# Top-32 attention with relative bias plus three-layer feed-forward, residual sum

A Trainium2 kernel in raw Bass, and a series of changes to it. Each change is traced through the code, then its result is given.

`setup` builds the bias bands, turned weights and masks; `project` normalises x, writes q, k and x as three bf16 parts and stores x plus the output bias in `out`. `attend` runs `NQ` quads of four heads, each in 32 tiles of 128 query rows, with quad 0 unrolled and the others in a `Fori`; its stages lag one another by a few tiles. Per tile the tensor engine forms scores in `ps_s` and transposes weights into `ps_t`; once in four tiles it sums heads in `ps_o`, and in three of four it does a slice of a feed-forward unit in `ps_f`, nine units per quad. The scalar engine empties PSUM, the vector engine selects the top 32, gpsimd splits the feed-forward results and adds into `acc`, and the sync engine moves data. In its block only counting semaphores order the engines, with slots chosen by tile, unit or quad number.

## The inputs

The reference program's inputs, by name, type and shape:

~~~text
L0_attn_x: float32 [8, 1024, 256]
L0_attn_Wq: float32 [256, 256]
L0_attn_bq: float32 [256]
L0_attn_Wk: float32 [256, 256]
L0_attn_bk: float32 [256]
L0_attn_Wv: float32 [256, 256]
L0_attn_bv: float32 [256]
L0_attn_Wo: float32 [256, 256]
L0_attn_bo: float32 [256]
L0_attn_head_gates: float32 [16]
L0_attn_rel_bias: float32 [255, 16]
L0_ffn_k0: bool [512, 1024]
L0_ffn_k1: bool [1024, 1024]
L0_ffn_k2: bool [1024, 256]
L0_ffn_s0: float32 []
L0_ffn_s1: float32 []
L0_ffn_s2: float32 []
~~~

## The kernel

This version passes the check below. Parts that the changes do not touch are left out, as marked.

~~~python
from contextlib import ExitStack
import concourse.bass as bass
from concourse import mybir
F32 = mybir.dt.float32
BF16 = mybir.dt.bfloat16
U8 = mybir.dt.uint8
ALU = mybir.AluOpType
ACT = mybir.ActivationFunctionType
P = 128
H, D = 16, 16
TOPK = 32
MAXPOS = 128
EPS = 1e-5
NEG = -3.0e38
CHUNKS = 24
HQ = 4
PD = 32
BAND = 5
QROWS = 96
PAIRS = [(0, 0), (0, 1), (1, 0), (1, 1), (0, 2), (2, 0)]
def holder(tick):
    def hold(eng, sem, value):
        eng.wait_ge(sem, value)
        if not isinstance(value, int):
            eng.sem_inc(tick, 1)
    return hold
def attention_ffn_kernel(nc, x, Wq, bq, Wk, bk, Wv, bv, Wo, bo, gates, rel, k0, k1, k2, s0, s1, s2, out):
    B, T, C = x.shape
    F0, F1 = k0.shape[1], k1.shape[1]
    KB = T // P
    NCH = B * 2
    CH = T // 2
    CT = CH // P
    CK = C // P
    QUADS = H // HQ
    TILES = KB * HQ
    BW = BAND * P
    FV = T // 2 + 2 * P
    assert CK == 2 and H * D == C and F0 == 1024 and F1 == 1024
    fvec = nc.dram_tensor("fvec", [H, FV], F32).ap()
    toep = nc.dram_tensor("toep", [H, P, 3 * BW], BF16).ap()
    q_parts = nc.dram_tensor("q_parts", [B, 3, C, T], BF16).ap()
    k_parts = nc.dram_tensor("k_parts", [B, 3, C, T], BF16).ap()
    v_pad = nc.dram_tensor("v_pad", [B, P, H, KB, PD], F32).ap()
    far_q = nc.dram_tensor("far_q", [3, KB, H, T], BF16).ap()
    block_of_key = nc.dram_tensor("block_of_key", [KB, T], BF16).ap()
    x_parts = nc.dram_tensor("x_parts", [B, P, CK, 3, T], BF16).ap()
    nc.disable_value_cache = True
    with ExitStack() as whole:
        def tensors(ctx):
            return (lambda n, s, d=F32: ctx.enter_context(nc.sbuf_tensor(n, s, d)),
                    lambda n, s, d=F32: ctx.enter_context(nc.psum_tensor(n, s, d)),
                    lambda n: ctx.enter_context(nc.semaphore(n)))
# ... lines 54 to 73 left out
def setup(nc, makers, g):
# ... lines 75 to 80 left out
    C, T, KB, CK, QUADS, BW, FV = (g[n] for n in ("C", "T", "KB", "CK", "QUADS", "BW", "FV"))
    NR = 2 * MAXPOS - 1
# ... lines 83 to 116 left out
    LOADS = 15 * 16
    with nc.Block() as block:
        @block.sync
        def _(sp):
            with nc.allow_non_contiguous_dma("short vectors"):
# ... lines 122 to 126 left out
                for dst, src in ((kb0, k0), (kb1, k1), (kb2, k2)):
                    sp.dma_start(dst[:, :, :], src.rearrange("(k p) n -> p k n", p=P)).then_inc(loaded, 16)
                for n, b in enumerate((bq, bk)):
                    sp.dma_start(bqk[:, n, :], b.rearrange("(m p) -> p m", p=P)).then_inc(loaded, 16)
# ... lines 131 to 133 left out
                for n, s in enumerate((s0, s1, s2)):
                    sp.dma_start(scales[:, n:n + 1], s.partition_broadcast(P)).then_inc(loaded, 16)
            sp.wait_ge(table_done, 1)
            sp.dma_start(fvec, fv[:, :]).then_inc(table_out, 16)
            sp.wait_ge(table_out, 16)
            for n in range(H // 4):
                if n:
                    sp.wait_ge(band_done, n)
                for h in range(4 * n, 4 * n + 4):
                    src = bass.AP(tensor=fvec.tensor, offset=h * FV, ap=[[1, P], [1, BW]])
                    sp.dma_start(t_f[:, h % 4, :], src).then_inc(band_in, 16)
                sp.wait_ge(band_done, n + 1)
                sp.dma_start(toep[4 * n:4 * n + 4].rearrange("h p c -> p h c"),
# ... lines 147 to 155 left out
        def _(pool):
            def link(ins, count=[0]):
                count[0] += 1
                ins.then_inc(pool_step, 1)
                pool.wait_ge(pool_step, count[0])
            link(pool.memset(ident[:, :], 0.0))
            pool.affine_select(out=ident[:, :], in_=ident[:, :], compare_op=ALU.not_equal, fill=1.0,
                               base=0, pattern=[[-1, P]], channel_multiplier=1).then_inc(ident_done, 1)
            link(pool.memset(flip[:, :], 0.0))
            pool.affine_select(out=flip[:, :], in_=flip[:, :], compare_op=ALU.not_equal, fill=1.0,
                               base=1 - P, pattern=[[1, P]], channel_multiplier=1)
            link(pool.memset(onehot[:, :, :], 1.0))
            pool.affine_select(out=onehot[:, :, :], in_=onehot[:, :, :], compare_op=ALU.is_equal, fill=0.0,
                               base=0, pattern=[[-1, KB], [0, P]], channel_multiplier=1).then_inc(ident_done, 1)
            link(pool.memset(m_lo[:, :], 1.0))
            link(pool.memset(m_hi[:, :], 1.0))
            link(pool.affine_select(out=m_lo[:, :], in_=m_lo[:, :], compare_op=ALU.is_ge, fill=0.0,
                                    base=-4, pattern=[[1, KB]], channel_multiplier=-1))
            pool.affine_select(out=m_hi[:, :], in_=m_hi[:, :], compare_op=ALU.is_ge, fill=0.0,
                               base=-2, pattern=[[-1, KB]], channel_multiplier=1).then_inc(ident_done, 1)
        @block.vector
        def _(dve):
            def link(ins, count=[0]):
                count[0] += 1
                ins.then_inc(dve_step, 1)
                dve.wait_ge(dve_step, count[0])
            def parts(dst, src):
                link(dve.tensor_copy(dst(0), src))
                link(dve.tensor_tensor(src, src, dst(0), ALU.subtract))
# ... lines 185 to 206 left out
            for n in range(H // 4):
                dve.wait_ge(band_in, 64 * (n + 1))
                if n:
                    dve.wait_ge(band_out, 16 * n)
                parts(lambda s: t_part[:, :, s, :], t_f[:, :, :]).then_inc(band_done, 1)
            dve.wait_ge(ident_done, 3)
            lo = far[:, 0, :].unsqueeze(2).broadcast_to([KB, H, KB])
# ... lines 214 to 225 left out
        def _(pe):
            pe.wait_ge(loaded, LOADS)
            pe.wait_ge(ident_done, 1)
            for w in range(3):
                for kk in range(CK):
                    for o in range(CK):
                        last = pe.transpose(ps_w[:, w, kk, o * P:(o + 1) * P],
                                            w_nat[:, w, o, kk * P:(kk + 1) * P], ident[:, :])
            last.then_inc(turned, 1)
            pe.wait_ge(wo_ready, CK)
            for q in range(QUADS):
                for o in range(CK):
                    last = pe.transpose(ps_o[:, q, o * P:(o + 1) * P],
                                        wo_pad[:, o, q * HQ:(q + 1) * HQ, :].rearrange("p h d -> p (h d)"),
                                        ident[:, :])
            last.then_inc(turned, 1)
        @block.scalar
        def _(act):
            act.wait_ge(turned, 1)
            for w in range(3):
                act.activation(wT[:, w, :, :], ps_w[:, w, :, :], ACT.Copy)
            act.wait_ge(turned, 2)
            for q in range(QUADS):
                act.activation(woT[:, q, :], ps_o[:, q, :], ACT.Copy)
def project(nc, makers, g):
# ... lines 251 to 253 left out
    C, CK, CT, CH, NCH = (g[n] for n in ("C", "CK", "CT", "CH", "NCH"))
    QK = 2 * CK
    NP = CK + QK
# ... lines 257 to 292 left out
    DVE_STEPS = CT + CT + 5 + 1
# ... lines 294 to 298 left out
    with nc.Block() as block:
        @block.sync
        def _(sp):
            def load_x(c):
                sp.dma_start(xt[:, :, :], x[c // 2].rearrange("(h t p) e -> h p t e", p=P, h=2)[c % 2])\
                  .then_inc(x_in, 16)
            def body(c, first, last):
                sp.wait_ge(xbo_ready, c + 2)
                sp.dma_start(out[c // 2].rearrange("(h t p) e -> h p t e", p=P, h=2)[c % 2], xbo[:, :, :])\
                  .then_inc(res_out, 16)
                if not last:
                    sp.wait_ge(x_used, 2 * (c + 1))
                    load_x(c + 1)
                for n in range(NP):
                    sp.wait_ge(parts_ready, c * NP + n + 1)
                    if n < CK:
                        dst = x_parts[c // 2].rearrange("p k s (h t) -> h k p s t", h=2)[c % 2, n]
                    else:
                        dst = (q_parts if n < 2 * CK else k_parts)[c // 2].rearrange(
                            "s (m p) (h t) -> h m p s t", p=P, h=2)[c % 2, n % CK]
                    sp.dma_start(dst, part[:, n % 2, :, :]).then_inc(parts_out[n % 2], 16)
                sp.wait_ge(slim_taken, (c + 1) * CT)
                sp.dma_start(v_pad[c // 2].rearrange("p h (f k) d -> f p h (k d)", f=2)[c % 2],
                             vt[:, :, :, :].rearrange("p h k d -> p h (k d)")).then_inc(v_out, 16)
            load_x(0)
            chunks(sp, body)
            for n in range(2):
                sp.wait_ge(parts_out[n], 16 * NCH * NP // 2)
            sp.wait_ge(v_out, 16 * NCH)
            sp.wait_ge(res_out, 16 * NCH)
        @block.gpsimd
        def _(pool):
            pool.memset(vt[:, :, :, :], 0.0).then_inc(xbo_ready, 1)
            def add_bias(c):
                hold(pool, x_in, 16 * (c + 1))
                pool.tensor_tensor(xbo[:, :, :], xt[:, :, :],
                                   boB[:, :].unsqueeze(1).broadcast_to([P, CT, C]), ALU.add)\
                    .then_inc(xbo_ready, 1)
                hold(pool, xbo_ready, c + 2)
                pool.sem_inc(x_used, 1)
            def body(c, first, last):
                for n in range(NP):
                    if n < CK:
                        hold(pool, xnT_ready, CK * c + n + 1)
                        src = xnT[:, n, :]
                    else:
                        hold(pool, wide_taken, c * QK + n - CK + 1)
                        src = piece[:, n % 2, :]
                    if not (first and n < 2):
                        hold(pool, parts_out[n % 2], 16 * (c * (NP // 2) + n // 2))
                    dst = part[:, n % 2, :, :]
                    for s in range(3):
                        pool.tensor_copy(dst[:, s, :], src).then_inc(parts_ready if s == 2 else pool_step, 1)
                        if s < 2:
                            pool.wait_ge(pool_step, 2 * s + 1)
                            pool.tensor_tensor(left[:, s, :], src, dst[:, s, :], ALU.subtract)\
                                .then_inc(pool_step, 1)
                            src = left[:, s, :]
                            pool.wait_ge(pool_step, 2 * s + 2)
                            if s == 1:
                                pool.sem_inc(pool_step, -4)
                if not last:
                    hold(pool, res_out, 16 * (c + 1))
                    add_bias(c + 1)
            add_bias(0)
            chunks(pool, body)
        @block.vector
        def _(dve):
            def norm(c):
# ... lines 368 to 374 left out
                hold(dve, dve_step, base + 2 * CT)
                dve.tensor_scalar(var[:, :], mv[:, :, 1], EPS, None, ALU.add).then_inc(var_ready, 1)
                hold(dve, std_ready, c + 1)
                dve.reciprocal(rstd[:, :], std[:, :]).then_inc(dve_step, 1)
                hold(dve, dve_step, base + 2 * CT + 1)
                dve.tensor_tensor(newt[:, :], rstd[:, :], rstd[:, :], ALU.mult).then_inc(dve_step, 1)
                hold(dve, dve_step, base + 2 * CT + 2)
                dve.tensor_tensor(newt[:, :], newt[:, :], var[:, :], ALU.mult).then_inc(dve_step, 1)
                hold(dve, dve_step, base + 2 * CT + 3)
                dve.tensor_scalar(newt[:, :], newt[:, :], -0.5, 1.5, ALU.mult, ALU.add).then_inc(dve_step, 1)
                hold(dve, dve_step, base + 2 * CT + 4)
                dve.tensor_tensor(rstd[:, :], rstd[:, :], newt[:, :], ALU.mult).then_inc(dve_step, 1)
                hold(dve, dve_step, base + 2 * CT + 5)
                for t in range(CT):
# ... lines 389 to 395 left out
            def body(c, first, last):
                if not first:
                    hold(dve, v_out, 16 * c)
                for t in range(CT):
                    hold(dve, slim_ready, c * CT + t + 1)
                    dve.tensor_tensor(vt[:, :, t, 0:D],
                                      ps_slim[:, t % 2, 0:C].rearrange("p (h d) -> p h d", d=D),
                                      bvB[:, :].rearrange("p (h d) -> p h d", d=D), ALU.add)\
                       .then_inc(slim_taken, 1)
                if not last:
                    hold(dve, x_turned, c + 1)
                    norm(c + 1)
# ... lines 408 to 411 left out
        def _(act):
            def root(c):
                act.wait_ge(var_ready, c + 1)
                act.activation(std[:, :], var[:, :], ACT.Sqrt).then_inc(std_ready, 1)
            def body(c, first, last):
                act.wait_ge(x_turned, c + 1)
                if not first:
                    act.wait_ge(parts_ready, (c - 1) * NP + CK)
                for kk in range(CK):
                    act.activation(xnT[:, kk, :], ps_x[:, kk, :], ACT.Copy).then_inc(xnT_ready, 1)
                for u in range(QK):
                    act.wait_ge(wide_ready, c * QK + u + 1)
                    if not (first and u < 2):
                        act.wait_ge(parts_ready, c * NP + CK + u - 1 if u >= 2 else c * NP - 1 + u)
                    w, m = u // CK, u % CK
                    act.activation(piece[:, u % 2, :], ps_wide[:, u % 2, :], ACT.Identity,
                                   bias=bqk[:, w, m:m + 1], scale=D ** -0.5 if w == 0 else 1.0)\
                       .then_inc(wide_taken, 1)
                if not last:
                    root(c + 1)
            root(0)
            chunks(act, body)
        @block.tensor
        def _(pe):
            def body(c, first, last):
                pe.wait_ge(xn_ready, c + 1)
                if not first:
                    pe.wait_ge(xnT_ready, CK * c)
                for kk in range(CK):
                    for t in range(CT):
                        tr = pe.transpose(ps_x[:, kk, t * P:(t + 1) * P], xn[:, t, kk * P:(kk + 1) * P],
                                          ident[:, :])
                tr.then_inc(x_turned, 1)
                pe.wait_ge(xnT_ready, CK * (c + 1))
                def wide(u, k, lhs, rhs):
                    if not (first and u < 2):
                        pe.wait_ge(wide_taken, c * QK + u - 1)
                    for n in range(k):
                        mm = pe.matmul(ps_wide[:, u % 2, :], lhs(n), rhs(n), start=(n == 0), stop=(n == k - 1))
                    mm.then_inc(wide_ready, 1)
                def slim(u, k, lhs, rhs):
                    if not (first and u < 2):
                        pe.wait_ge(slim_taken, c * CT + u - 1)
                    for n in range(k):
                        mm = pe.matmul(ps_slim[:, u % 2, 0:C], lhs(n), rhs(n), start=(n == 0), stop=(n == k - 1))
                    mm.then_inc(slim_ready, 1)
                for u in range(QK):
                    w, m = u // CK, u % CK
                    wide(u, CK, lambda n: wT[:, w, n, m * P:(m + 1) * P], lambda n: xnT[:, n, :])
                for t in range(CT):
                    slim(t, CK, lambda n: xnT[:, n, t * P:(t + 1) * P], lambda n: wT[:, 2, n, :])
            chunks(pe, body)
def attend(nc, makers, g):
# ... lines 465 to 469 left out
    B, T, C, KB, QUADS, TILES, BW = (g[n] for n in ("B", "T", "C", "KB", "QUADS", "TILES", "BW"))
    NQ = B * QUADS
    NT = NQ * TILES
    FT = T // QUADS
    MT = w1.shape[1]
    UNITS = MT // 2 * 2 + 1
    HU = UNITS - 1
    MMS = 12
    K_ROWS = QROWS + 3 * KB
    PV_LAG, OUT_LAG = 9, 11
    PE_PV, PE_OUT = 10, 12
# ... lines 481 to 484 left out
    s_sb = sb("s_sb", [P, 4, T])
    work = sb("work", [P, T])
    cand = sb("cand", [P, 4, 8 * (CHUNKS + 1)])
    rest = sb("rest", [P, 8 + 3 * CHUNKS])
    eighth = sb("eighth", [P, CHUNKS])
    unseen = sb("unseen", [P, 2])
    hides = sb("hides", [P, 2])
    hidden_sb = sb("hidden_sb", [1, 4])
    ones = sb("ones", [P, 1])
    e_sb = sb("e_sb", [P, 4, T])
    pT = sb("pT", [P, 2, HQ, KB, P])
    top = sb("top", [P, 4, TOPK])
    neg_max = sb("neg_max", [P, 4])
    den = sb("den", [P, 2, HQ])
    rden = sb("rden", [P, 2, HQ])
    rwide = sb("rwide", [P, HQ, PD])
    oT = sb("oT", [P, P])
    rT = sb("rT", [P, P])
    attnT = sb("attnT", [P, 2, P])
    y = sb("y", [P, 2, C])
    acc = sb("acc", [P, 2, KB, C])
    ps_s = psum("ps_s", [P, 2, T])
    ps_t = psum("ps_t", [P, 2, 512])
    ps_o = psum("ps_o2", [P, 512])
    ps_f = psum("ps_f", [P, 2, FT])
    flag = ps_o[0:1, 0:1]
    yc = 2 * P
    xp = sb("xp", [P, C // P, 3, FT], BF16)
    h0 = sb("h0", [P, MT, 3, FT], BF16)
    h1 = sb("h1", [P, MT, 3, FT], BF16)
    hf = sb("hf", [P, 2, 2, FT])
    qk_in = sem("qk_in")
    band_in = sem("band_in2")
    xp_in = sem("xp_in")
    ffn_ready = sem("ffn_ready")
    ffn_taken = sem("ffn_taken")
    split_step = sem("split_step")
    h_ready = sem("h_ready")
    acc_f = sem("acc_f")
    v_in = sem("v_in")
    once_in = sem("once_in")
    acc_in = sem("acc_in")
    out_sent = sem("out_sent")
    s_ready = sem("s_ready")
# ... lines 529 to 532 left out
    hides_ready = sem("hides_ready")
    hidden_ready = sem("hidden_ready")
    hidden_in = sem("hidden_in")
    ones_ready = sem("ones_ready")
    max_ready = sem("max_ready")
    neg_ready = sem("neg_ready")
    e_ready = sem("e_ready")
    p_ready = sem("p_ready")
    p_turned = sem("p_turned")
    pT_ready = sem("pT_ready")
    rden_ready = sem("rden_ready")
    rwide_ready = sem("rwide_ready")
    pv_ready = sem("pv_ready")
    pv_taken = sem("pv_taken")
    attn_ready = sem("attn_ready")
    y_ready = sem("y_ready")
    y_taken = sem("y_taken")
    acc_y = sem("acc_y")
    hold = holder(sem("tick2"))
    QK_IN = 16 * (2 * len(PAIRS) + 1)
    def ffn_slot(i):
        if i % HQ == PE_PV % HQ:
            return None
        f = i // HQ * (HQ - 1) + (i % HQ if i % HQ < PE_PV % HQ else i % HQ - 1)
        if f < MT // 2:
            return f, 0, True
        f -= MT // 2
        return MT // 2 + f // 4, f % 4, f % 4 == 3
    def quads(eng, body, lag):
        for i in range(TILES):
            body(0, i, True)
        with eng.Fori(1, NQ) as q:
            for i in range(TILES):
                body(q, i, False)
        if lag:
            for i in range(lag):
                body(NQ, i, False)
    with nc.Block() as block:
        @block.sync
        def _(sp):
            def load_qk(b, hq, slot):
                h = HQ * hq
                for r, (a, c) in enumerate(PAIRS):
                    for dst, src, s in ((q_sb, q_parts, a), (k_sb, k_parts, c)):
                        sp.dma_start(dst[D * r:D * (r + 1), slot, :, :],
                                     src[b, s, h * D:(h + HQ) * D, :].rearrange("(j d) t -> d j t", d=D))\
                          .then_inc(qk_in, 16)
                sp.dma_start(q_sb[QROWS:K_ROWS, slot, :, :],
                             far_q[:, :, h:h + HQ, :].rearrange("s r j t -> (s r) j t")).then_inc(qk_in, 16)
            def load_band(hq):
                sp.dma_start(band[:, :, :, :].rearrange("p j s c -> p j (s c)"),
                             toep[HQ * hq:HQ * (hq + 1)].rearrange("h p c -> p h c")).then_inc(band_in, 16)
            def load_xp(b, hq):
                sp.dma_start(xp[:, :, :, :], x_parts[b, :, :, :, FT * hq:FT * (hq + 1)]).then_inc(xp_in, 16)
# ... lines 587 to 590 left out
            def load_acc(b, slot):
                sp.dma_start(acc[:, slot, :, :], out[b].rearrange("(t p) e -> p t e", p=P)).then_inc(acc_in, 16)
            def store_acc(n, b, slot):
                hold(sp, acc_y, KB * (n + 1))
                hold(sp, acc_f, n + 1)
                sp.dma_start(out[b].rearrange("(t p) e -> p t e", p=P), acc[:, slot, :, :]).then_inc(out_sent, 16)
                hold(sp, out_sent, 16 * (n + 1))
            load_band(0)
# ... lines 599 to 605 left out
            def quad(hq, b, new_heads, last_of_heads):
                n = hq * B + b
                first, last = hq == 0 and new_heads, hq == QUADS - 1 and last_of_heads
                nb, nh, slot = (0, hq + 1, B % 2) if last_of_heads else (b + 1, hq, (b + 1) % 2)
                if not first:
                    hold(sp, s_ready, n * TILES)
                    if new_heads:
                        load_band(hq)
                if not last:
                    hold(sp, qk_in, QK_IN * (n + 1))
                    load_qk(nb, nh, slot)
                    hold(sp, ffn_ready, n * UNITS + MT // 2)
                    load_xp(nb, nh)
                if not first:
                    hold(sp, pv_ready, n * KB)
                    load_v(b, hq)
                    store_acc(n - 1, B - 1 if new_heads else b - 1, (b + 1) % 2)
                if not last:
                    hold(sp, acc_in, 16 * (n + 1))
                    load_acc(nb, slot)
            for hq in range(QUADS):
                quad(hq, 0, True, False)
                with sp.Fori(1, B - 1) as b:
                    quad(hq, b, False, False)
                quad(hq, B - 1, False, True)
            store_acc(NQ - 1, B - 1, (NQ - 1) % 2)
        @block.tensor
        def _(pe):
            def scores(q, i):
                qi, j, slot = i // HQ, i % HQ, q % 2
                t = q * TILES + i
                ps = ps_s[:, i % 2, :]
                near = range(max(qi - 3, 0), min(qi + 2, KB))
                for half in range(2):
                    blocks = [k for k in near if k // 4 == half]
                    mm = pe.matmul(ps[:, half * 512:(half + 1) * 512],
                                   q_sb[0:K_ROWS, slot, j, qi * P:(qi + 1) * P],
                                   k_sb[0:K_ROWS, slot, j, half * 512:(half + 1) * 512],
                                   start=True, stop=not blocks)
                    for s in range(3 if blocks else 0):
                        c = (blocks[0] - qi + 3) * P
                        w = len(blocks) * P
                        mm = pe.matmul(ps[:, blocks[0] * P:blocks[0] * P + w], flip[:, :],
                                       band[:, j, s, c:c + w], start=False, stop=(s == 2))
                mm.then_inc(s_ready, 1)
            def feed_forward(q, first, unit, quarter, last):
                if quarter == 0 and not (first and unit == 0):
                    pe.wait_ge(ffn_taken, q * UNITS + unit)
                if unit == 0:
                    pe.wait_ge(xp_in, 16 * (q + 1))
                ks = range(C // P) if unit < MT // 2 else (2 * quarter, 2 * quarter + 1)
                if unit == MT // 2:
                    pe.wait_ge(h_ready, q * HU + quarter + 1)
                if unit == HU:
                    pe.wait_ge(h_ready, q * HU + MT // 2 + quarter + 1)
                for k in ks:
                    for s in range(3):
                        for u in range(2):
                            if unit < MT // 2:
                                m = 2 * unit + u
                                lhs, rhs = w0[:, k, m * P:(m + 1) * P], xp[:, k, s, :]
                            elif unit < HU:
                                m = 2 * (unit - MT // 2) + u
                                lhs, rhs = w1[:, k, m * P:(m + 1) * P], h0[:, k, s, :]
                            else:
                                lhs, rhs = h1[:, k, s, u * P:(u + 1) * P], w2[:, k, :]
                            mm = pe.matmul(ps_f[:, u, :], lhs, rhs,
                                           start=(quarter == 0 and k == 0 and s == 0 and u == 0),
                                           stop=(last and k == ks[-1] and s == 2), skip_group_check=True)
                if last:
                    mm.then_inc(ffn_ready, 1)
            def turn(t, i):
                for half in range(2):
                    if not (isinstance(t, int) and t == 0):
                        pe.wait_ge(pT_ready, 2 * t - 1 + half)
                    for k in range(4 * half, 4 * half + 4):
                        tr = pe.transpose(ps_t[:, half, (k % 4) * P:(k % 4 + 1) * P],
                                          e_sb[:, i % 4, k * P:(k + 1) * P], ident[:, :])
                    tr.then_inc(p_turned, 1)
            def body(q, i, first):
                t = q * TILES + i
                over = isinstance(q, int) and q == NQ
                if not over:
                    if i == 0:
                        if first:
                            pe.wait_ge(once_in, 48)
                        pe.wait_ge(qk_in, QK_IN * (q + 1))
                        pe.wait_ge(band_in, 16 * (q // B + 1))
                    if not (first and i < 2):
                        pe.wait_ge(s_taken, t - 1)
                    scores(q, i)
                    if ffn_slot(i):
                        feed_forward(q, first, *ffn_slot(i))
                if not (first and i < 5) and not (over and i >= 5):
                    pe.wait_ge(p_ready, t - 4)
                    turn(t - 5, i - 5)
                if not (first and i < 3) and not (over and i >= 3):
                    if first and i == 3:
                        pe.wait_ge(ones_ready, 1)
                    pe.wait_ge(hides_ready, t - 2)
                    if not (first and i < 4):
                        pe.wait_ge(hidden_in, t - 3)
                    if (i - 1) % HQ == PE_OUT % HQ and not (first and i <= PE_OUT):
                        pe.wait_ge(y_taken, q * KB + (i - 1 - PE_OUT) // HQ + 1)
                    if (i - 1) % HQ == PE_PV % HQ and not (first and i <= PE_PV):
                        pe.wait_ge(pv_taken, q * KB + (i - 1 - PE_PV) // HQ + 1)
                    pe.matmul(flag, hides[:, (i - 3) % 2:(i - 3) % 2 + 1], ones[:, :],
                              start=True, stop=True).then_inc(hidden_ready, 1)
                if i % HQ == PE_PV % HQ and not (first and i < PE_PV) and not (over and i >= PE_PV):
                    m = q * KB + (i - PE_PV) // HQ
                    mp = ((i - PE_PV) // HQ) % 2
                    if i == PE_PV:
                        pe.wait_ge(v_in, 16 * (q + 1))
                    pe.wait_ge(pT_ready, 2 * HQ * (m + 1))
                    if not (over and i >= 3):
                        pe.wait_ge(hidden_in, t - 2)
                    else:
                        pe.wait_ge(y_taken, m)
                    for k in range(KB):
                        for j in range(HQ):
                            mm = pe.matmul(ps_o[PD * j:PD * (j + 1), 0:P], v_sb[:, j, k, :], pT[:, mp, j, k, :],
                                           start=(k == 0), stop=(k == KB - 1))
                    pe.wait_ge(rwide_ready, m + 1)
                    mm = pe.transpose(ps_o[:, P:2 * P], rwide[:, :, :].rearrange("p j d -> p (j d)"), ident[:, :])
                    mm.then_inc(pv_ready, 1)
                if i % HQ == PE_OUT % HQ and not (first and i < PE_OUT) and not (over and i >= PE_OUT):
                    m = q * KB + (i - PE_OUT) // HQ
                    mp = ((i - PE_OUT) // HQ) % 2
                    hq = q // B if i >= PE_OUT else (q - 1) // B
                    pe.wait_ge(attn_ready, m + 1)
                    if not (over and i >= 3):
                        pe.wait_ge(hidden_in, t - 2)
                    pe.matmul(ps_o[:, yc:yc + C], attnT[:, mp, :], woT[:, hq, :], start=True, stop=True)\
                      .then_inc(y_ready, 1)
            quads(pe, body, PE_OUT)
        @block.scalar
        def _(act):
            def body(q, i, first):
                t = q * TILES + i
                over = isinstance(q, int) and q == NQ
                if not over:
                    act.wait_ge(s_ready, t + 1)
                    if not (first and i < 4):
                        act.wait_ge(p_ready, t - 3)
                    act.activation(s_sb[:, i % 4, :], ps_s[:, i % 2, :], ACT.Copy).then_inc(s_taken, 1)
                if not (first and i < 2) and not (over and i >= 2):
                    act.wait_ge(neg_ready, t - 1)
                    if not (first and i < 6):
                        act.wait_ge(p_turned, 2 * (t - 5))
                    act.activation(e_sb[:, (i - 2) % 4, :], s_sb[:, (i - 2) % 4, :], ACT.Exp,
                                   bias=neg_max[:, (i - 2) % 4:(i - 2) % 4 + 1]).then_inc(e_ready, 1)
                if not over and ffn_slot(i) and ffn_slot(i)[2]:
                    unit = ffn_slot(i)[0]
                    act.wait_ge(ffn_ready, q * UNITS + unit + 1)
                    if unit >= 2:
                        act.wait_ge(h_ready, q * HU + unit - 1)
                    elif not first:
                        act.wait_ge(*((acc_f, q), (h_ready, q * HU))[unit])
                    layer = 2 if unit == HU else unit // (MT // 2)
                    act.activation(hf[:, unit % 2, :, :], ps_f[:, :, :], ACT.Identity if layer == 2 else ACT.Relu,
                                   scale=scales[:, layer:layer + 1]).then_inc(ffn_taken, 1)
                if not (first and i < 4) and not (over and i >= 4):
                    mp, j = ((i - 4) // HQ) % 2, i % HQ
                    if not (first and i < 12):
                        act.wait_ge(pv_ready, q * KB + (i - 12) // HQ + 1)
                    for half in range(2):
                        act.wait_ge(p_turned, 2 * (t - 4) + 1 + half)
                        act.activation(pT[:, mp, j, 4 * half:4 * half + 4, :], ps_t[:, half, :], ACT.Copy)\
                           .then_inc(pT_ready, 1)
                if i % HQ == (PV_LAG + 1) % HQ and not (first and i < PV_LAG + 1) and not (over and i > PV_LAG):
                    m = q * KB + (i - PV_LAG - 1) // HQ
                    act.wait_ge(pv_ready, m + 1)
                    if not (first and i == PV_LAG + 1):
                        act.wait_ge(attn_ready, m)
                    act.activation(oT[:, :], ps_o[:, 0:P], ACT.Copy)
                    act.activation(rT[:, :], ps_o[:, P:2 * P], ACT.Copy).then_inc(pv_taken, 1)
                if not (first and i < 2) and not (over and i >= 2):
                    act.wait_ge(hidden_ready, t - 1)
                    act.activation(hidden_sb[:, (i - 2) % 4:(i - 2) % 4 + 1], flag, ACT.Copy)\
                       .then_inc(hidden_in, 1)
                if i % HQ == OUT_LAG % HQ and not (first and i < OUT_LAG) and not (over and i >= OUT_LAG):
                    m = q * KB + (i - OUT_LAG) // HQ
                    act.wait_ge(y_ready, m + 1)
                    if not (first and i < OUT_LAG + 2 * HQ):
                        act.wait_ge(acc_y, m - 1)
                    act.activation(y[:, ((i - OUT_LAG) // HQ) % 2, :], ps_o[:, yc:yc + C], ACT.Copy)\
                       .then_inc(y_taken, 1)
            quads(act, body, OUT_LAG)
        @block.gpsimd
        def _(pool):
            pool.memset(ones[:, :], 1.0).then_inc(ones_ready, 1)
            def body(q, i, first):
                t = q * TILES + i
                over = isinstance(q, int) and q == NQ
                if not over:
                    hold(pool, max_ready, t + 1)
                    if not (first and i < 4):
                        hold(pool, e_ready, t - 3)
                    pool.tensor_scalar(neg_max[:, i % 4:i % 4 + 1], top[:, i % 4, 0:1], -1.0, None, ALU.mult)\
                        .then_inc(neg_ready, 1)
                    if ffn_slot(i) and ffn_slot(i)[2]:
                        unit = ffn_slot(i)[0]
                        hold(pool, ffn_taken, q * UNITS + unit + 1)
                        src = hf[:, unit % 2, :, :]
                        if unit < HU:
                            u = unit % (MT // 2)
                            dst = (h0, h1)[unit // (MT // 2)][:, 2 * u:2 * u + 2, :, :]
                            for s in range(3):
                                pool.tensor_copy(dst[:, :, s, :], src).then_inc(h_ready if s == 2 else split_step, 1)
                                if s < 2:
                                    pool.wait_ge(split_step, 2 * s + 1)
                                    pool.tensor_tensor(src, src, dst[:, :, s, :], ALU.subtract)\
                                        .then_inc(split_step, 1)
                                    pool.wait_ge(split_step, 2 * s + 2)
                                    if s == 1:
                                        pool.sem_inc(split_step, -4)
                        else:
                            hold(pool, acc_y, q * KB + (i - PE_OUT) // HQ + 1)
                            a = acc[:, :, :, :].rearrange("p s (g u) e -> p s g u e", u=2)[:, q % 2, q // B, :, :]
                            pool.tensor_tensor(a, a, src, ALU.add).then_inc(acc_f, 1)
                if i % HQ == 0 and not (first and i < HQ):
                    m = q * KB + i // HQ - 1
                    if not (over and i > 0):
                        hold(pool, rden_ready, m + 1)
                        if not (first and i < 2 * HQ):
                            hold(pool, pv_ready, m)
                        pool.tensor_copy(rwide[:, :, :],
                                         rden[:, (i // HQ - 1) % 2, :].unsqueeze(2).broadcast_to([P, HQ, PD]))\
                            .then_inc(rwide_ready, 1)
                if i % HQ == (PV_LAG + 1) % HQ and not (first and i < PV_LAG + 1) and not (over and i > PV_LAG):
                    m = q * KB + (i - PV_LAG - 1) // HQ
                    mp = ((i - PV_LAG - 1) // HQ) % 2
                    hold(pool, pv_taken, m + 1)
                    if not (first and i < PV_LAG + 1 + 2 * HQ):
                        hold(pool, y_ready, m - 1)
                    pool.tensor_tensor(attnT[:, mp, :], oT[:, :], rT[:, :], ALU.mult).then_inc(attn_ready, 1)
                if i % HQ == (OUT_LAG + 1) % HQ and not (first and i < OUT_LAG + 1) and not (over and i > OUT_LAG):
                    m = q * KB + (i - OUT_LAG - 1) // HQ
                    tile = (i - OUT_LAG - 1) // HQ
                    if tile % KB == 0:
                        hold(pool, acc_in, 16 * (q + 1))
                    if i == 0:
                        hold(pool, acc_f, q)
                    hold(pool, y_taken, m + 1)
                    a = acc[:, (q if i > OUT_LAG else q + 1) % 2, tile % KB, :]
                    pool.tensor_tensor(a, a, y[:, tile % 2, :], ALU.add).then_inc(acc_y, 1)
            quads(pool, body, OUT_LAG + 1)
        @block.vector
        def _(dve):
            CHAIN = 2 * (TOPK // 8) - 1
            def part_of(s, c):
                n = (T // 4 - c + CHUNKS - 1) // CHUNKS
                return bass.AP(tensor=s.tensor, offset=s.offset + 4 * c, ap=[s.ap[0], [4 * CHUNKS, n], [1, 4]])
            def ranks(i, a, b):
                return cand[:, i % 4, 8 + (a - 1) * CHUNKS:8 + b * CHUNKS].rearrange("p (r c) -> p r c", c=CHUNKS)
            def exact(i):
                s, tp, w = s_sb[:, i % 4, :], top[:, i % 4, :], work[:, :]
                for n in range(1, TOPK // 8):
                    dve.match_replace(w, tp[:, 8 * n - 8:8 * n], s if n == 1 else w, NEG).then_inc(exact_step, 1)
                    dve.wait_ge(exact_step, 2 * n - 1)
                    dve.max(tp[:, 8 * n:8 * n + 8], w).then_inc(exact_step, 1)
                    if n < TOPK // 8 - 1:
                        dve.wait_ge(exact_step, 2 * n)
                dve.wait_ge(exact_step, CHAIN - 1)
                dve.sem_inc(exact_step, 1 - CHAIN)
            def body(q, i, first):
                t = q * TILES + i
                over = isinstance(q, int) and q == NQ
                chunks = iter([] if over else range(CHUNKS))
                picks = not (first and i < 1) and not (over and i >= 1)
                masks = not (first and i < 2)
                def fill(n):
                    for _ in range(n):
                        c = next(chunks, None)
                        if c is not None:
                            ins = dve.max(ranks(i, 1, 8)[:, :, c], part_of(s_sb[:, i % 4, :], c))
                            if c == 3 and picks:
                                ins.then_inc(max_ready, 1)
                            if c == CHUNKS - 1:
                                ins.then_inc(cand_ready, 1)
                if not over:
                    hold(dve, s_taken, t + 1)
                if picks:
# ... lines 889 to 895 left out
                    dve.wait_ge(top_step, 1)
                    dve.max(tp[:, 0:8], src).then_inc(top_step, 1)
                    if over:
                        dve.wait_ge(top_step, 2)
# ... lines 900 to 913 left out
                if masks:
# ... lines 915 to 921 left out
                    dve.scalar_tensor_tensor(out=e, in0=s, scalar=top[:, (i - 2) % 4, TOPK - 1:TOPK], in1=e,
                                             op0=ALU.is_ge, op1=ALU.mult, accum_out=den[:, mp, j:j + 1])\
                       .then_inc(p_ready, 1)
                if picks:
                    dve.wait_ge(top_step, CHAIN + 2)
# ... lines 927 to 929 left out
                if masks and j == HQ - 1:
                    m = q * KB + (i - 2) // HQ
                    hold(dve, p_ready, t - 1)
                    if not (first and i < 3 * HQ):
                        hold(dve, rwide_ready, m - 1)
                    dve.reciprocal(rden[:, mp, :], den[:, mp, :]).then_inc(rden_ready, 1)
            quads(dve, body, 2)
_INS = ["L0_attn_x", "L0_attn_Wq", "L0_attn_bq", "L0_attn_Wk", "L0_attn_bk", "L0_attn_Wv", "L0_attn_bv",
        "L0_attn_Wo", "L0_attn_bo", "L0_attn_head_gates", "L0_attn_rel_bias", "L0_ffn_k0", "L0_ffn_k1",
        "L0_ffn_k2", "L0_ffn_s0", "L0_ffn_s1", "L0_ffn_s2"]
def kernel(**inputs):
# ... lines 941 to 946 left out
    for name in _INS:
# ... lines 948 to 950 left out
        args.append(nc.dram_tensor(f"in_{name}_dram", a.shape, _mybir.dt.from_np(a.dtype), kind="ExternalInput").ap())
    out = nc.dram_tensor("out_0_dram", inputs["L0_attn_x"].shape, F32, kind="ExternalOutput").ap()
# ... lines 953 to 956 left out
~~~

## The check

Each version is built for the chip and then run in the instruction-level simulator with its race detector on. The run must end, and the outputs must be finite and agree with the reference within bounds. A version can fail by a data race (a PSUM bank conflict among them), a semaphore race, a deadlock, NaN or inf, wrong values, a read of memory that it has not written, or a refusal by the build. The simulator fills memory that was never written with NaN and refuses most reads of bytes that still belong to an earlier tile.

## Change 1, to the kernel above

~~~diff
--- before.py
+++ after.py
@@ -558,6 +558,11 @@
             return f, 0, True
         f -= MT // 2
         return MT // 2 + f // 4, f % 4, f % 4 == 3
+    def ended_unit(i):
+        work = ffn_slot((i - 1) % TILES)
+        return work[0] if work and work[2] else None
+    def hf_slot(unit):
+        return 1 if unit == HU else unit % 2
     def quads(eng, body, lag):
         for i in range(TILES):
             body(0, i, True)
@@ -694,8 +699,6 @@
                     if not (first and i < 2):
                         pe.wait_ge(s_taken, t - 1)
                     scores(q, i)
-                    if ffn_slot(i):
-                        feed_forward(q, first, *ffn_slot(i))
                 if not (first and i < 5) and not (over and i >= 5):
                     pe.wait_ge(p_ready, t - 4)
                     turn(t - 5, i - 5)
@@ -737,6 +740,8 @@
                         pe.wait_ge(hidden_in, t - 2)
                     pe.matmul(ps_o[:, yc:yc + C], attnT[:, mp, :], woT[:, hq, :], start=True, stop=True)\
                       .then_inc(y_ready, 1)
+                if not over and ffn_slot(i):
+                    feed_forward(q, first, *ffn_slot(i))
             quads(pe, body, PE_OUT)
         @block.scalar
         def _(act):
@@ -754,15 +759,19 @@
                         act.wait_ge(p_turned, 2 * (t - 5))
                     act.activation(e_sb[:, (i - 2) % 4, :], s_sb[:, (i - 2) % 4, :], ACT.Exp,
                                    bias=neg_max[:, (i - 2) % 4:(i - 2) % 4 + 1]).then_inc(e_ready, 1)
-                if not over and ffn_slot(i) and ffn_slot(i)[2]:
-                    unit = ffn_slot(i)[0]
-                    act.wait_ge(ffn_ready, q * UNITS + unit + 1)
-                    if unit >= 2:
-                        act.wait_ge(h_ready, q * HU + unit - 1)
+                unit = ended_unit(i)
+                if unit is not None and not (first and i == 0) and not (over and i > 0):
+                    f = q if i else q - 1
+                    act.wait_ge(ffn_ready, f * UNITS + unit + 1)
+                    if unit == HU:
+                        act.wait_ge(h_ready, f * HU + HU)
+                    elif unit >= 2:
+                        act.wait_ge(h_ready, f * HU + unit - 1)
                     elif not first:
-                        act.wait_ge(*((acc_f, q), (h_ready, q * HU))[unit])
+                        act.wait_ge(*((h_ready, q * HU - 1), (acc_f, q))[unit])
                     layer = 2 if unit == HU else unit // (MT // 2)
-                    act.activation(hf[:, unit % 2, :, :], ps_f[:, :, :], ACT.Identity if layer == 2 else ACT.Relu,
+                    act.activation(hf[:, hf_slot(unit), :, :], ps_f[:, :, :],
+                                   ACT.Identity if layer == 2 else ACT.Relu,
                                    scale=scales[:, layer:layer + 1]).then_inc(ffn_taken, 1)
                 if not (first and i < 4) and not (over and i >= 4):
                     mp, j = ((i - 4) // HQ) % 2, i % HQ
@@ -803,26 +812,27 @@
                         hold(pool, e_ready, t - 3)
                     pool.tensor_scalar(neg_max[:, i % 4:i % 4 + 1], top[:, i % 4, 0:1], -1.0, None, ALU.mult)\
                         .then_inc(neg_ready, 1)
-                    if ffn_slot(i) and ffn_slot(i)[2]:
-                        unit = ffn_slot(i)[0]
-                        hold(pool, ffn_taken, q * UNITS + unit + 1)
-                        src = hf[:, unit % 2, :, :]
-                        if unit < HU:
-                            u = unit % (MT // 2)
-                            dst = (h0, h1)[unit // (MT // 2)][:, 2 * u:2 * u + 2, :, :]
-                            for s in range(3):
-                                pool.tensor_copy(dst[:, :, s, :], src).then_inc(h_ready if s == 2 else split_step, 1)
-                                if s < 2:
-                                    pool.wait_ge(split_step, 2 * s + 1)
-                                    pool.tensor_tensor(src, src, dst[:, :, s, :], ALU.subtract)\
-                                        .then_inc(split_step, 1)
-                                    pool.wait_ge(split_step, 2 * s + 2)
-                                    if s == 1:
-                                        pool.sem_inc(split_step, -4)
-                        else:
-                            hold(pool, acc_y, q * KB + (i - PE_OUT) // HQ + 1)
-                            a = acc[:, :, :, :].rearrange("p s (g u) e -> p s g u e", u=2)[:, q % 2, q // B, :, :]
-                            pool.tensor_tensor(a, a, src, ALU.add).then_inc(acc_f, 1)
+                unit = ended_unit(i)
+                if unit is not None and not (first and i == 0) and not (over and i > 0):
+                    f = q if i else q - 1
+                    hold(pool, ffn_taken, f * UNITS + unit + 1)
+                    src = hf[:, hf_slot(unit), :, :]
+                    if unit < HU:
+                        u = unit % (MT // 2)
+                        dst = (h0, h1)[unit // (MT // 2)][:, 2 * u:2 * u + 2, :, :]
+                        for s in range(3):
+                            pool.tensor_copy(dst[:, :, s, :], src).then_inc(h_ready if s == 2 else split_step, 1)
+                            if s < 2:
+                                pool.wait_ge(split_step, 2 * s + 1)
+                                pool.tensor_tensor(src, src, dst[:, :, s, :], ALU.subtract)\
+                                    .then_inc(split_step, 1)
+                                pool.wait_ge(split_step, 2 * s + 2)
+                                if s == 1:
+                                    pool.sem_inc(split_step, -4)
+                    else:
+                        hold(pool, acc_y, f * KB + (TILES - 1 - OUT_LAG) // HQ)
+                        a = acc[:, :, :, :].rearrange("p s (g u) e -> p s g u e", u=2)[:, (q + 1) % 2, f // B, :, :]
+                        pool.tensor_tensor(a, a, src, ALU.add).then_inc(acc_f, 1)
                 if i % HQ == 0 and not (first and i < HQ):
                     m = q * KB + i // HQ - 1
                     if not (over and i > 0):
~~~

The change moves `feed_forward` to the end of the tensor engine's body and lets the scalar and gpsimd engines handle each finished unit one tile later, with unit `HU` in `hf` slot 1. Two things are to be checked: whether every `hf` slot is overwritten only after its last reader has finished, and whether the delayed add for unit `HU` uses the right `acc` slot and a reachable `acc_y` count.

`hf_slot` sends units 0, 2, 4 and 6 to slot 0 and units 1, 3, 5, 7 and 8 (`HU`) to slot 1. Gpsimd raises `h_ready` on a unit's third `tensor_copy`, its last access to the slot, and `acc_f` on the add of unit 8. The scalar engine waits for `f * HU + unit - 1` before units 2 to 7, which counts the split of `unit - 2`. Before unit 8, `f * HU + HU` counts unit 7. Before unit 0, `q * HU - 1` counts unit 6 of the previous quad, and before unit 1, `acc_f` at `q` counts its unit 8. Each wait names the slot's previous reader.

Unit 8 ends at tile 31, so gpsimd adds it at `i` = 0 with `f = q - 1`; `(q + 1) % 2` has the parity of `f`. The count is 20 // 4 = 5. Quad `f` raises `acc_y` at `i` = 12, 16, 20, 24 and 28, then at 0, 4 and 8 of the next quad. The unit step stands before the add at `i` = 0, so exactly five increments precede it. That sixth add then waits for `acc_f` at `q`, which the unit has just supplied.

Verdict: it passes the check.

Result: the version passed the check.

## Change 2, to the kernel above

~~~diff
--- before.py
+++ after.py
@@ -711,6 +711,9 @@
                         pe.wait_ge(pv_taken, q * KB + (i - 1 - PE_PV) // HQ + 1)
                     pe.matmul(flag, hides[:, (i - 3) % 2:(i - 3) % 2 + 1], ones[:, :],
                               start=True, stop=True).then_inc(hidden_ready, 1)
+                if not (first and i < 5) and not (over and i >= 5):
+                    pe.wait_ge(p_ready, t - 4)
+                    turn(t - 5, i - 5)
                 if i % HQ == PE_PV % HQ and not (first and i < PE_PV) and not (over and i >= PE_PV):
                     m = q * KB + (i - PE_PV) // HQ
                     mp = ((i - PE_PV) // HQ) % 2
@@ -772,6 +775,10 @@
                         act.wait_ge(p_turned, 2 * (t - 4) + 1 + half)
                         act.activation(pT[:, mp, j, 4 * half:4 * half + 4, :], ps_t[:, half, :], ACT.Copy)\
                            .then_inc(pT_ready, 1)
+                if not (first and i < 2) and not (over and i >= 2):
+                    act.wait_ge(hidden_ready, t - 1)
+                    act.activation(hidden_sb[:, (i - 2) % 4:(i - 2) % 4 + 1], flag, ACT.Copy)\
+                       .then_inc(hidden_in, 1)
                 if i % HQ == (PV_LAG + 1) % HQ and not (first and i < PV_LAG + 1) and not (over and i > PV_LAG):
                     m = q * KB + (i - PV_LAG - 1) // HQ
                     act.wait_ge(pv_ready, m + 1)
@@ -779,10 +786,6 @@
                         act.wait_ge(attn_ready, m)
                     act.activation(oT[:, :], ps_o[:, 0:P], ACT.Copy)
                     act.activation(rT[:, :], ps_o[:, P:2 * P], ACT.Copy).then_inc(pv_taken, 1)
-                if not (first and i < 2) and not (over and i >= 2):
-                    act.wait_ge(hidden_ready, t - 1)
-                    act.activation(hidden_sb[:, (i - 2) % 4:(i - 2) % 4 + 1], flag, ACT.Copy)\
-                       .then_inc(hidden_in, 1)
                 if i % HQ == OUT_LAG % HQ and not (first and i < OUT_LAG) and not (over and i >= OUT_LAG):
                     m = q * KB + (i - OUT_LAG) // HQ
                     act.wait_ge(y_ready, m + 1)
~~~

The change adds a `turn` call after the `flag` matmul and moves the scalar engine's copy of `flag` ahead of its copies into `oT` and `rT`. Two things are to be checked: whether `p_turned` advances by the two per tile that the scalar engine's waits count, and whether the `hidden_ready` wait can be met before the same body has raised `pv_taken`.

`turn` raises `p_turned` once per half of `ps_t`. Its guard `pe.wait_ge(pT_ready, 2 * t - 1 + half)` is skipped when `t` is the integer 0. The body now calls `turn(t - 5, i - 5)` twice, so the count rises by four per tile, while the scalar engine's `2 * (t - 4) + 1 + half` counts two.

In body 5 of quad 0 the first `turn(0, 0)` brings `p_turned` to 1, which lets scalar body 4 read half 0 of `ps_t`. After the `flag` matmul comes `turn(0, 0)` again: its `p_ready` wait for 1 is already met and no `pT_ready` wait is made. The tensor engine rewrites half 0 with nothing ordering it against that read. The Trainium skill, "PSUM — Partial Sum Buffer", calls this pairing in one bank and quadrant a collision that corrupts the read, so this is a real data race on `ps_t`.

The moved copy is a second fault. Scalar body 10 waits for `hidden_ready` at 9, from tensor body 11, whose `flag` matmul first waits for `pv_taken` at 1, raised only after that copy. Body 5 is reached earlier.

Verdict: it fails with a data race.

Result: the version failed with a data race.

~~~text
PsumBankConflict: PSUM bank conflict (core 0): Activation READ(ps_t) and the earlier PE WRITE(ps_t) both use PSUM bank 4, partitions 0-31, and nothing orders them: the earlier instruction is PE instruction #509 and engine Activation is only synchronized with PE instructions through #500. Two engines may not access one 2048-byte PSUM bank within the same 32-partition quadrant at the same time, reads included and whether or not their bytes overlap (here partitions 0-127 on PE and 0-127 on Activation): the bank is one single-ported RAM per partition and the hardware does not arbitrate. On trn2 the NEFF runs to completion and NRT reports TRAINIUM_NC_ERROR_TYPE_PSUM_COLLISION (NRT_EXEC_COMPLETED_WITH_ERR, code 1004), a colliding read can return corrupted data and a colliding Activation or DVE write is mostly dropped; measured for every pairing of a PE write, an Activation read or write and a DVE read or write in one block, clean across quadrants and across banks. Order the two with a semaphore wait, or put them on different banks. (neuron-cc's scheduler fences such pairs, in a pass concourse does not run; Tile serializes the accesses to each PSUM bank.)
[cut]
~~~

## Change 3, to the kernel above

~~~diff
--- before.py
+++ after.py
@@ -558,6 +558,11 @@
             return f, 0, True
         f -= MT // 2
         return MT // 2 + f // 4, f % 4, f % 4 == 3
+    def ended_unit(i):
+        work = ffn_slot((i - 1) % TILES)
+        return work[0] if work and work[2] else None
+    def hf_slot(unit):
+        return 1 if unit == HU else unit % 2
     def quads(eng, body, lag):
         for i in range(TILES):
             body(0, i, True)
@@ -694,8 +699,6 @@
                     if not (first and i < 2):
                         pe.wait_ge(s_taken, t - 1)
                     scores(q, i)
-                    if ffn_slot(i):
-                        feed_forward(q, first, *ffn_slot(i))
                 if not (first and i < 5) and not (over and i >= 5):
                     pe.wait_ge(p_ready, t - 4)
                     turn(t - 5, i - 5)
@@ -737,6 +740,8 @@
                         pe.wait_ge(hidden_in, t - 2)
                     pe.matmul(ps_o[:, yc:yc + C], attnT[:, mp, :], woT[:, hq, :], start=True, stop=True)\
                       .then_inc(y_ready, 1)
+                if not over and ffn_slot(i):
+                    feed_forward(q, first, *ffn_slot(i))
             quads(pe, body, PE_OUT)
         @block.scalar
         def _(act):
@@ -754,15 +759,19 @@
                         act.wait_ge(p_turned, 2 * (t - 5))
                     act.activation(e_sb[:, (i - 2) % 4, :], s_sb[:, (i - 2) % 4, :], ACT.Exp,
                                    bias=neg_max[:, (i - 2) % 4:(i - 2) % 4 + 1]).then_inc(e_ready, 1)
-                if not over and ffn_slot(i) and ffn_slot(i)[2]:
-                    unit = ffn_slot(i)[0]
-                    act.wait_ge(ffn_ready, q * UNITS + unit + 1)
-                    if unit >= 2:
-                        act.wait_ge(h_ready, q * HU + unit - 1)
+                unit = ended_unit(i)
+                if unit is not None and not (first and i == 0) and not (over and i > 0):
+                    f = q if i else q - 1
+                    act.wait_ge(ffn_ready, f * UNITS + unit + 1)
+                    if unit == HU:
+                        act.wait_ge(h_ready, f * HU + HU)
+                    elif unit >= 2:
+                        act.wait_ge(h_ready, f * HU + unit - 1)
                     elif not first:
-                        act.wait_ge(*((acc_f, q), (h_ready, q * HU))[unit])
+                        act.wait_ge(*((h_ready, q * HU - 1), (acc_f, q))[unit])
                     layer = 2 if unit == HU else unit // (MT // 2)
-                    act.activation(hf[:, unit % 2, :, :], ps_f[:, :, :], ACT.Identity if layer == 2 else ACT.Relu,
+                    act.activation(hf[:, hf_slot(unit), :, :], ps_f[:, :, :],
+                                   ACT.Identity if layer == 2 else ACT.Relu,
                                    scale=scales[:, layer:layer + 1]).then_inc(ffn_taken, 1)
                 if not (first and i < 4) and not (over and i >= 4):
                     mp, j = ((i - 4) // HQ) % 2, i % HQ
~~~

The change moves `feed_forward` to the end of the tensor engine's body and has the scalar engine empty `ps_f` one tile later through `hf_slot`, leaving the gpsimd code as printed. Two things are to be checked: whether gpsimd reads unit `HU` from the `hf` slot that the scalar engine fills, and whether the scalar engine's `h_ready` and `acc_f` waits cover gpsimd's last access to each slot.

The scalar engine writes unit `HU`, number 8, into `hf[:, hf_slot(unit), :, :]`, which is slot 1. Gpsimd's code still has `src = hf[:, unit % 2, :, :]`, slot 0 for unit 8, and finds there what two subtractions left of unit 6. The sum in `acc` is therefore wrong, a fault that only a comparison of the outputs would show.

Gpsimd's last access to slot 0 in a quad is thus the add that raises `acc_f`. Before unit 0 the scalar engine waits on `(h_ready, q * HU - 1)`, which counts unit 6; the `acc_f` wait stands before unit 1, which uses slot 1.

In body 31 of quad 0 gpsimd raises `neg_ready` to 32, waits for `ffn_taken` at 9 and then adds. Scalar body 0 of quad 1 supplies that 9. Scalar body 1 then waits for `neg_ready` at 32, `ffn_ready` at 10 and `h_ready` at 7, and all three can be reached without the add. Its write of unit 0 into slot 0 is unordered with the add's read of slot 0: a data race on `hf`, met before any output is compared.

Verdict: it fails with a data race.

Result: the version failed with a data race.

~~~text
RaceCondition: Single-core race (core 0)
WRITE(hf) without proper synchronization with prior op READ(hf) which is Pool instruction #605, but this WRITE is only synchronized with Pool instructions through #604.
Prior Instruction I-10892 :  PL TensorTensor wait:S[acc_y]>=5 out=[dt.float32@acc_set:[[4096, 128], [1, 512]]] in=[dt.float32@acc_set:[[4096, 128], [1, 512]], dt.float32@hf_set:[[1024, 128], [1, 512]]] op=AluOpType.add  update:S[acc_f]++1
Current Instruction I-8698 : ACT Activation wait:S[h_ready]>=R[Activation_tmp_8695] out=[dt.float32@hf_set:[[1024, 128], [1, 512]]] in=[dt.float32@ps_f_set:[[512, 128], [1, 512]], 0, dt.float32@scales_set:[[3, 128], [1, 1]], 0] func=ActivationFunctionType.Relu  update:S[ffn_taken]++1
~~~
